# A change to a kernel

A Trainium2 kernel in Tile for eight cores. Each change is traced through the code before it is run; then its result is given, and at the end why.

## The inputs

From the reference program:

~~~python
kernel_name = 'mk_xattn_seq_d2_seqx_r2_c2e7a7'
~~~

The reference program's inputs, by name, type and shape, before any split over the cores:

~~~text
x: bfloat16 [16, 256, 2048]
ctx_4096: bfloat16 [16, 256, 2048]
mask_Bx1x4096_ff1: bfloat16 [16, 1, 2048]
L0_xattn_Wq: bfloat16 [256, 256]
L0_xattn_bq: bfloat16 [256]
L0_xattn_Wk: bfloat16 [256, 256]
L0_xattn_bk: bfloat16 [256]
L0_xattn_Wv: bfloat16 [256, 256]
L0_xattn_bv: bfloat16 [256]
L0_xattn_Wo: bfloat16 [256, 256]
L0_xattn_bo: bfloat16 [256]
L0_xattn_gn_w: bfloat16 [256]
L0_xattn_gn_b: bfloat16 [256]
L1_xattn_W_in: bfloat16 [768, 256]
L1_xattn_b_in: bfloat16 [768]
L1_xattn_W_out: bfloat16 [256, 256]
L1_xattn_b_out: bfloat16 [256]
~~~

## The kernel

This version passes the check below.

~~~python
import concourse.bass as bass
from concourse import mybir
from concourse.libnrt import PhysicalAddress, get_dma_mask_from_physical, logical_to_physical_core_id
from concourse.masks import make_identity
I32 = mybir.dt.int32
BF = mybir.dt.bfloat16
F32 = mybir.dt.float32
AF = mybir.ActivationFunctionType
ALU = mybir.AluOpType
AX = mybir.AxisListType
ET = mybir.EngineType
PSUM = bass.MemoryType.PSUM
CORES = ("core_a", "core_b", "hbm")
L = 2048
EPS = 1e-5
NEG = -1e30
LIMIT = 75.0
def input_shard_spec():
    return {"x": (CORES, None, None), "ctx_4096": (CORES, None, None),
            "mask_Bx1x4096_ff1": (CORES, None, None)}
def kernel(tc, ins, outs):
    nc = tc.nc
    out = outs[0]
    with (
        tc.tile_pool(name="const", bufs=1) as cp,
        tc.tile_pool(name="land_dram", bufs=1, space=bass.MemoryType.DRAM) as dp,
        tc.tile_pool(name="mm", bufs=3, space=PSUM) as pmm,
        tc.tile_pool(name="gr", bufs=1, space=PSUM) as pgr,
        tc.tile_pool(name="sc", bufs=1, space=PSUM) as psc,
        tc.tile_pool(name="av", bufs=1, space=PSUM) as pav,
    ):
        K = Kern(tc, nc, ins, out, cp, pmm, psc, pav)
        K.pgr = pgr
        with tc.tile_pool(name="land", bufs=1) as lp, tc.tile_pool(name="main", bufs=1) as mp:
            K.mp = mp
            K.loads()
            land = {}
            for r in range(1, 8):
                for k in range(4):
                    if r >= 6 and k < 2 or (r, k) == (5, 0):
                        land[r, k] = dp.tile([128, L], BF, name=f"land{r}_{k}")
                    else:
                        land[r, k] = lp.tile([128, L], BF, name=f"land{r}_{k}")
            with tc.collective(replica_groups=[list(range(8))], shared_outs=[t[:] for t in land.values()], sems=28) as cc:
                K.cc, K.land = cc, land
                with tc.manual_schedule(engines={ET.PE, ET.Activation, ET.DVE, ET.Pool}):
                    K.run()
class Kern:
    def __init__(self, tc, nc, ins, out, cp, pmm, psc, pav):
        self.tc, self.nc, self.ins, self.out = tc, nc, ins, out
        self.cp, self.pmm, self.psc, self.pav = cp, pmm, psc, pav
        self.nmm, self.gram_done = 0, False
    def mm(self, shape, dt=F32):
        self.nmm += 1
        if self.gram_done and self.nmm % 4 == 0:
            return self.pgr.tile(shape, dt, name="pg", tag="pg")
        return self.pmm.tile(shape, dt, name="mm", tag="mm")
    def t(self, shape, dt, tag, bufs=1):
        return self.mp.tile(shape, dt, name=tag, tag=tag, bufs=bufs)
    def loads(self):
        nc, cp, ins = self.nc, self.cp, self.ins
        ld = nc.sync.dma_start
        self.B, self.C, self.xo = [dict(), dict()], {}, []
        self.make_consts()
        for b in range(2):
            B = self.B[b]
            B["y"] = self.t([128, 2, L], BF, "y", 2)
            B["xo"] = [self.t([128, L], BF, f"xo{j}", 2) for j in range(2)]
            self.xo.append(B["xo"])
            B["acc"] = self.t([128, 48], F32, "acc", 2)
            B["st"] = self.t([128, 32], F32, "st", 2)
            B["bd"] = self.t([128, 4], F32, "bd", 2)
            B["yT"] = {}
        self.offs, tot = {}, 0
        order = ("L1_xattn_b_in", "L0_xattn_bq", "L0_xattn_bk", "L0_xattn_bv", "L0_xattn_bo", "L0_xattn_gn_w", "L1_xattn_b_out")
        for nm in order:
            self.offs[nm] = tot
            tot += ins[nm].shape[0]
        self.vec = cp.tile([1, tot], BF, name="vec")
        def ctx(b, n):
            sl = slice(512 * n, 512 * n + 512)
            ld(out=self.B[b]["y"][:, :, sl], in_=ins["ctx_4096"][b, :, sl].rearrange("(t p) l -> p t l", p=128))
        def weight(pool, nm, nb):
            w = pool.tile([128, nb, 256], BF, name="n" + nm, tag="n" + nm)
            ld(out=w[:], in_=ins[nm].rearrange("(t p) c -> p t c", p=128))
            return w
        def vecload(nm):
            n, o = ins[nm].shape[0], self.offs[nm]
            ld(out=self.vec[0:1, o:o + n], in_=ins[nm].rearrange("(o n) -> o n", o=1))
        win = self.win = self.t([128, 6, 256], BF, "win")
        ld(out=win[:], in_=ins["L1_xattn_W_in"].rearrange("(t p) c -> p t c", p=128))
        ctx(0, 0)
        vecload("L1_xattn_b_in")
        for n in range(1, 4):
            ctx(0, n)
        self.nat = {nm: weight(self.mp, nm, 2) for nm in ("L0_xattn_Wk", "L0_xattn_Wq")}
        vecload("L0_xattn_bq")
        vecload("L0_xattn_bk")
        for nm in ("L0_xattn_Wo", "L1_xattn_W_out"):
            self.nat[nm] = weight(self.mp, nm, 2)
        self.Wv0 = weight(cp, "L0_xattn_Wv", 2)
        for j in range(2):
            ld(out=self.xo[0][j][:], in_=ins["x"][0, 128 * j:128 * j + 128, :])
        for nm in ("L0_xattn_bv", "L0_xattn_bo", "L0_xattn_gn_w", "L1_xattn_b_out"):
            vecload(nm)
        self.mrows = self.t([32, 128], BF, "mrows")
        ld(out=self.mrows[:], in_=ins["mask_Bx1x4096_ff1"].rearrange("b o (t p) -> (b o t) p", p=128))
        for n in range(4):
            ctx(1, n)
        for j in range(2):
            ld(out=self.xo[1][j][:], in_=ins["x"][1, 128 * j:128 * j + 128, :])
    def make_consts(self):
        nc, cp = self.nc, self.cp
        self.zero = cp.tile([128, 512], BF, name="zero")
        nc.vector.memset(self.zero[:], 0.0)
        self.ident = cp.tile([128, 128], BF, name="ident")
        make_identity(nc, self.ident[:])
        self.one = cp.tile([1, 128], BF, name="one")
        nc.vector.memset(self.one[:], 1.0)
        self.ones32 = cp.tile([128, 128], F32, name="ones32")
        nc.vector.memset(self.ones32[:], 1.0)
        self.avg = cp.tile([128, 128], F32, name="avg")
        nc.vector.memset(self.avg[:], 1.0 / (256.0 * L))
        self.negm = cp.tile([128, 128], F32, name="negm")
        nc.vector.memset(self.negm[:], NEG)
        for j in range(4):
            nc.vector.memset(self.negm[32 * j:32 * j + 32, 32 * j:32 * j + 32], 0.0)
        self.mhalf = cp.tile([128, 2], F32, name="mhalf")
        nc.vector.memset(self.mhalf[:], -0.5)
        self.vt = [cp.tile([128, 4, 8, 33], BF, name=f"v{i}") for i in range(2)]
        for v in self.vt:
            nc.gpsimd.memset(v[:, :, :, 32:33], 1.0)
        self.yTt = [cp.tile([128, 4, 258], BF, name=f"yT{i}") for i in range(2)]
        for v in self.yTt:
            nc.gpsimd.memset(v[:, :, 256:257], 1.0)
        self.hm, self.onesb = cp.tile([128, 4], BF, name="hm"), cp.tile([128, 128], BF, name="onesb")
        nc.gpsimd.memset(self.hm[:], 0.0)
        for r in range(4):
            nc.gpsimd.memset(self.hm[32 * r:32 * r + 32, r:r + 1], 1.0)
        nc.gpsimd.memset(self.onesb[:], 1.0)
        nc.scalar.activation(self.mhalf[:, 0:1], self.ones32[:, 0:1], AF.Copy, scale=-0.5)
    def trw(self, dst, srcs):
        nc = self.nc
        ps = self.mm([128, 2, 512], BF)
        n = 0
        for src, blks in srcs:
            for bk in blks:
                for ct in range(2):
                    nc.tensor.transpose(ps[:, ct, 128 * n:128 * n + 128], src[:, bk, 128 * ct:128 * ct + 128], self.ident[:])
                n += 1
        nc.vector.tensor_copy(dst[:, 0, :], ps[:, 0, 0:128 * n])
        nc.scalar.copy(dst[:, 1, :], ps[:, 1, 0:128 * n])
    def setup_in(self):
        nc, cp = self.nc, self.cp
        self.WinT = cp.tile([128, 2, 768], BF, name="WinT")
        self.trw(self.WinT[:, :, 0:512], [(self.win, range(4))])
        self.trw(self.WinT[:, :, 512:768], [(self.win, range(4, 6))])
        self.cols = cp.tile([128, 10], F32, name="cols")
        ps = self.pav.tile([128, 2, 512], F32, name="av", tag="av")[:, 0, :]
        for j in range(2):
            nc.tensor.matmul(ps[:, j:j + 1], self.vec[0:1, 128 * j:128 * j + 128], self.one[0:1, 0:1], start=True, stop=True)
        nc.vector.tensor_copy(self.cols[:, 0:2], ps[:, 0:2])
    def setup_qk(self):
        cp = self.cp
        self.WqkT = cp.tile([128, 2, 512], BF, name="WqkT")
        self.trw(self.WqkT[:], [(self.nat["L0_xattn_Wq"], range(2)), (self.nat["L0_xattn_Wk"], range(2))])
        self.bkL = cp.tile([1, 256], F32, name="bkL")
        ak = self.offs["L0_xattn_bk"]
        self.nc.vector.tensor_scalar(self.bkL[:], self.vec[0:1, ak:ak + 256], float(L), None, op0=ALU.mult)
    def setup_o(self):
        nc, cp, vec, offs = self.nc, self.cp, self.vec, self.offs
        Wo = cp.tile([128, 2, 512], BF, name="WoT")
        self.trw(Wo[:], [(self.nat["L0_xattn_Wo"], range(2)), (self.nat["L1_xattn_W_out"], range(2))])
        self.WoT, self.WoutT = Wo[:, :, 0:256], Wo[:, :, 256:512]
        cols = [("L0_xattn_bv", 0), ("L0_xattn_bo", 0), ("L0_xattn_gn_w", 0), ("L1_xattn_b_in", 512)]
        ps = self.mm([128, 64])
        for i, (nm, o) in enumerate(cols):
            for j in range(2):
                a = offs[nm] + o + 128 * j
                nc.tensor.matmul(ps[:, 2 * i + j:2 * i + j + 1], vec[0:1, a:a + 128], self.one[0:1, 0:1], start=True, stop=True)
        nc.vector.tensor_copy(self.cols[:, 2:10], ps[:, 0:8])
        self.bv0c = cp.tile([128, 2], BF, name="bv0c")
        nc.vector.tensor_copy(self.bv0c[:], self.cols[:, 2:4])
    def setup_out(self):
        nc, cp = self.nc, self.cp
        pm = self.mm([128, 1024], BF)
        nc.tensor.transpose(pm[:, 0:32], self.mrows[:], self.ident[0:32, 0:32])
        self.maskc = cp.tile([128, 32], F32, name="maskc")
        nc.vector.tensor_copy(self.maskc[:], pm[:, 0:32])
        eq = self.t([128, 32], F32, "eq")
        nc.vector.tensor_scalar(eq[:], self.maskc[:], 1.0, None, op0=ALU.is_equal)
        self.mok = cp.tile([128, 2], F32, name="mok")
        nc.vector.tensor_reduce(self.mok[:], eq[:].rearrange("p (b t) -> p b t", b=2), axis=AX.X, op=ALU.min)
    def run(self):
        q = self
        wm = q.psc.tile([128, 2, 512], F32, name="sc", tag="sc")
        for _ in range(9):
            q.nc.tensor.matmul(wm[:, 0, :], q.zero[:, 0:128], q.zero[:], start=True, stop=True)
        q.pgt = q.pgr.tile([128, 512], F32, name="pg", tag="pg")
        q.setup_in()
        q.yt(0, 0)
        q.qk(0, 0)
        q.yt(0, 1)
        q.sqr(0, 0)
        q.qk(0, 1)
        q.sqr(0, 1)
        q.gr(0, 0)
        q.vproj(0)
        q.gr(0, 1)
        q.bd1(0)
        q.yt(0, 2)
        q.bd2(0)
        fill = [
            "gr 0 2,yt 0 3|setup_qk|gr 0 3,gevac 0|setup_o|ch1 0|",
            "ch2 0|yt 1 0|ch3 0|gr 1 0,yt 1 1|ch3b 0|gr 1 1",
            "ch4 0|yt 1 2|ch5 0|gr 1 2|o 0 0|o 0 1",
            "o 0 2|yt 1 3|o 0 3|gr 1 3,gevac 1|stats 0|ch1 1",
            "setup_out|z 0 0|ch2 1|z 0 1|guard 0|ch3 1,z 0 2",
            "z 0 3,ch3b 1|guard_b 0|flag 0,finish 0|scale 0,ch4 1||ch5 1",
            "o 1 0|o 1 1|o 1 2|o 1 3||",
            "stats 1|guard 1|znq 1 0|znq 1 1,zsq 1 0 0||zsq 1 0 1,zsq 1 1 0",
        ]
        def do(tasks):
            for t in tasks.split(","):
                if t:
                    nm, *a = t.split()
                    getattr(q, nm)(*[int(v) for v in a])
        for s in range(8):
            f = fill[s].split("|")
            if s < 7:
                q.qk(s + 1, 0)
            if 0 < s < 7:
                q.bd2(s)
            do(f[0])
            if s == 7:
                q.bd2(s)
            if s < 7:
                q.sqr(s + 1, 0)
            q.scav(s, 0)
            do(f[1])
            if s < 7:
                q.qk(s + 1, 1)
            do(f[2])
            if s < 7:
                q.sqr(s + 1, 1)
            q.scav(s, 1)
            do(f[3])
            if s < 7:
                q.vproj(s + 1)
            do(f[4])
            if s > 0:
                q.tr(s - 1)
            do(f[5])
            if s < 7:
                q.bd1(s + 1)
        q.scav(8, 0)
        q.scav(8, 1)
        q.znq(1, 2)
        q.tr(7, (0,))
        q.tr(7, (1,))
        q.zsq(1, 1, 1)
        q.zsq(1, 2)
        q.guard_b(1)
        q.zmm(1, 3)
        q.flag(1)
        q.zst(1, 3)
        q.zsq(1, 3)
        q.finish(1)
        q.scale(1)
    def yt(self, b, g):
        nc, PE, B = self.nc, self.nc.tensor, self.B[b]
        B["yT"][g] = yT = self.yTt[g % 2]
        ps = self.mm([128, 4, 256], BF)
        for i in range(4):
            lt = 4 * g + i
            for ct in range(2):
                PE.transpose(ps[:, i, 128 * ct:128 * ct + 128], B["y"][:, ct, 128 * lt:128 * lt + 128], self.ident[:])
        (nc.vector.tensor_copy if g % 2 else nc.scalar.copy)(yT[:, :, 0:256], ps[:])
    def gr(self, b, g):
        PE, B = self.nc.tensor, self.B[b]
        if g == 0:
            B["pg"] = self.pgt
            PE.matmul(B["pg"][:], self.zero[:, 0:128], self.zero[:], start=True, stop=False, skip_group_check=True)
        pg, yT = B["pg"], B["yT"][g]
        for i in range(4):
            last = g == 3 and i == 3
            PE.matmul(pg[:, 0:257], yT[:, i, 0:128], yT[:, i, 0:257], start=False, stop=last, skip_group_check=True)
            PE.matmul(pg[:, 257:386], yT[:, i, 128:256], yT[:, i, 128:257], start=False, stop=last, skip_group_check=True)
    def gevac(self, b):
        V, B = self.nc.vector, self.B[b]
        pg = B["pg"]
        B["G"] = G = self.t([128, 2, 256], BF, "G")
        B["sc"] = sc = self.t([128, 2], BF, "sc")
        if b == 1:
            self.nmm, self.gram_done = 0, True
        V.tensor_copy(G[:, 0, :], pg[:, 0:256])
        self.nc.scalar.copy(G[:, 1, 128:256], pg[:, 257:385])
        V.tensor_copy(sc[:, 0:1], pg[:, 256:257])
        V.tensor_copy(sc[:, 1:2], pg[:, 385:386])
    def ch1(self, b):
        PE, V, B = self.nc.tensor, self.nc.vector, self.B[b]
        G, sc = B["G"], B["sc"]
        pt = self.mm([128, 1024], BF)
        PE.transpose(pt[:, 0:128], G[:, 0, 128:256], self.ident[:])
        V.tensor_copy(G[:, 1, 0:128], pt[:, 0:128])
        pr = self.mm([1, 512])
        for k in range(2):
            PE.matmul(pr[:], sc[:, k:k + 1], self.WqkT[:, k, :], start=(k == 0), stop=(k == 1))
        B["rows"] = rows = self.t([1, 512], BF, "rows")
        self.nc.scalar.copy(rows[:, 0:256], pr[:, 0:256])
        V.tensor_tensor(rows[:, 256:512], pr[:, 256:512], self.bkL[:], op=ALU.add)
    def ch2(self, b):
        PE, B = self.nc.tensor, self.B[b]
        ph = self.mm([128, 2, 256])
        for m in range(2):
            for k in range(2):
                PE.matmul(ph[:, m, :], B["G"][:, k, 128 * m:128 * m + 128], self.WqkT[:, k, 256:512], start=(k == 0), stop=(k == 1))
        B["H"] = H = self.t([128, 2, 256], BF, "H")
        self.nc.scalar.copy(H[:], ph[:])
    def ch3(self, b):
        PE, V, S, B = self.nc.tensor, self.nc.vector, self.nc.scalar, self.B[b]
        H, rows, st = B["H"], B["rows"], B["st"]
        p0 = self.mm([128, 2, 128])
        aq, ak = self.offs["L0_xattn_bq"], self.offs["L0_xattn_bk"]
        for j in range(2):
            sl = slice(128 * j, 128 * j + 128)
            for k in range(2):
                PE.matmul(p0[:, j, :], self.WqkT[:, k, sl], H[:, k, sl], start=(k == 0), stop=False)
            PE.matmul(p0[:, j, :], self.vec[0:1, aq + 128 * j:aq + 128 * j + 128], rows[:, 256 + 128 * j:384 + 128 * j], start=False, stop=False)
            PE.matmul(p0[:, j, :], rows[:, sl], self.vec[0:1, ak + 128 * j:ak + 128 * j + 128], start=False, stop=True)
        s0 = self.t([128, 2, 128], F32, "s0")
        V.scalar_tensor_tensor(s0[:], in0=p0[:], scalar=1.0 / 16.0, in1=self.negm[:].unsqueeze(1).broadcast_to([128, 2, 128]), op0=ALU.mult, op1=ALU.add)
        V.tensor_reduce(st[:, 0:2], s0[:], axis=AX.X, op=ALU.max, negate=True)
        B["A0"] = A0 = self.t([128, 2, 128], BF, "A0")
        for j in range(2):
            S.activation(A0[:, j, :], s0[:, j, :], AF.Exp, bias=st[:, j:j + 1], accum_out=st[:, 2 + j:3 + j])
    def ch3b(self, b):
        V, B = self.nc.vector, self.B[b]
        A0, st = B["A0"], B["st"]
        V.reciprocal(st[:, 4:6], st[:, 2:4])
        V.tensor_tensor(A0[:], A0[:], st[:, 4:6].unsqueeze(2).broadcast_to([128, 2, 128]), op=ALU.mult)
    def ch4(self, b):
        PE, B = self.nc.tensor, self.B[b]
        A0 = B["A0"]
        p1 = self.mm([128, 2, 256])
        for j in range(2):
            PE.matmul(p1[:, j, :], A0[:, j, :], self.WoT[:, j, :], start=True, stop=True)
        B["T1"] = T1 = self.t([128, 2, 256], BF, "T1")
        self.nc.scalar.copy(T1[:], p1[:])
    def ch5(self, b):
        PE, V, B = self.nc.tensor, self.nc.vector, self.B[b]
        T1, st = B["T1"], B["st"]
        p2 = self.mm([128, 2, 256])
        for j in range(2):
            for k in range(2):
                PE.matmul(p2[:, j, :], self.Wv0[:, k, 128 * j:128 * j + 128], T1[:, k, :], start=(k == 0), stop=(k == 1))
        B["MT"] = MT = self.t([128, 2, 256], BF, "MT", 2)
        self.nc.scalar.copy(MT[:], p2[:])
        p3 = self.mm([128, 2])
        for j in range(2):
            for k in range(2):
                PE.matmul(p3[:, j:j + 1], T1[:, k, 128 * j:128 * j + 128], self.bv0c[:, k:k + 1], start=(k == 0), stop=(k == 1))
        V.tensor_tensor(st[:, 6:8], p3[:], self.cols[:, 4:6], op=ALU.add)
    def qk(self, s, j):
        b, n = divmod(s, 4)
        PE, V, S, B = self.nc.tensor, self.nc.vector, self.nc.scalar, self.B[b]
        sl = slice(512 * n, 512 * n + 512)
        if j == 0:
            self.C[s] = dict(q=self.t([128, 2, 512], BF, "q", 2), k=self.t([128, 2, 512], BF, "k", 2))
        C = self.C[s]
        for w, nm in ((0, "q"), (256, "k")):
            ps = self.mm([128, 512])
            for k in range(2):
                PE.matmul(ps[:], self.WinT[:, k, w + 128 * j:w + 128 * j + 128], B["y"][:, k, sl], start=(k == 0), stop=(k == 1))
            if w == 0:
                V.tensor_scalar(C[nm][:, j, :], ps[:], self.cols[:, j:j + 1], None, op0=ALU.add)
            else:
                S.copy(C[nm][:, j, :], ps[:])
    def sqr(self, s, j):
        G, C = self.nc.gpsimd, self.C[s]
        m = self.t([128, 2, 512], BF, "sq", 2)
        for a, nm in enumerate("qk"):
            v = C[nm][:, j, :]
            (self.nc.vector if s == 0 else G).tensor_tensor(m[:, a], v, v, op=ALU.mult)
        if j == 0:
            (self.nc.vector if s == 0 else G).tensor_tensor(m[:, :, 0:256], m[:, :, 0:256], m[:, :, 256:512], op=ALU.add)
        C.setdefault("sq", []).append(m)
    def bd1(self, s):
        V, PE, C = self.nc.vector, self.nc.tensor, self.C[s]
        st = C["st"] = self.gram_done
        ps = (self.mm([128, 52]) if self.gram_done else self.pgt[:, 400 + 56 * (s % 2):452 + 56 * (s % 2)])
        C["bp"] = ps[:, 48:49]
        ps = ps[:, 0:48].rearrange("p (n r) -> p n r", r=4)
        n = 0
        for j in range(2):
            for a in range(2):
                for h in range(4 if j else 2):
                    PE.matmul(ps[:, n, :], C["sq"][j][:, a, 128 * h:128 * h + 128], self.hm[:], start=st, stop=True, skip_group_check=not st)
                    n += 1
        f = self.t([128, 1], F32, "bdm", 2)
        V.tensor_reduce(f[:], ps[:, 0:n].rearrange("p n r -> p (n r)"), axis=AX.X, op=ALU.max)
        C["fb"] = fb = self.t([128, 1], BF, "bdf", 2)
        V.tensor_scalar(fb[:], f[:], LIMIT * 32.0 ** 0.5, None, op0=ALU.is_le)
    def bd2(self, s):
        C, n = self.C[s], s % 4
        ps = C["bp"]
        self.nc.tensor.matmul(ps, self.onesb[:], C["fb"][:], start=C["st"], stop=True, skip_group_check=not C["st"])
        self.nc.vector.tensor_scalar(self.B[s // 4]["bd"][:, n:n + 1], ps, 127.5, 32.0 ** -0.5, op0=ALU.is_ge, op1=ALU.mult)
    def vproj(self, s):
        b, n = divmod(s, 4)
        PE, V, B, C = self.nc.tensor, self.nc.vector, self.B[b], self.C[s]
        C["v"] = v = self.vt[s % 2]
        for i in range(2):
            ps = self.mm([128, 2, 8, 32])
            for u in range(2):
                lt = 4 * n + 2 * i + u
                for k in range(2):
                    PE.matmul(ps[:, u], B["y"][:, k, 128 * lt:128 * lt + 128], self.WinT[:, k, 512:768], start=(k == 0), stop=(k == 1))
            (V.tensor_copy if i else self.nc.scalar.copy)(v[:, 2 * i:2 * i + 2, :, 0:32], ps[:])
    def scav(self, s, g):
        nc, PE, V, S = self.nc, self.nc.tensor, self.nc.vector, self.nc.scalar
        av = s > 0
        if av:
            Cp = self.C[s - 1]
            if s == 8 and g == 1:
                pa = self.psc.tile([128, 2, 512], F32, name="sc", tag="sc")
            else:
                pa = self.pav.tile([128, 2, 512], F32, name="av", tag="av")
            def phase(ph):
                for h in range(8):
                    et, gg, r = h // 4, (h % 4) // 2, h % 2
                    for c in range(2):
                        u = c ^ ph
                        i = 2 * g + u
                        PE.matmul(pa[64 * c:64 * c + 64, u, 33 * h:33 * h + 33], Cp["P"][gg][64 * c:64 * c + 64, r, et, i, :],
                                  Cp["v"][64 * c:64 * c + 64, i, h, :], start=True, stop=True)
            phase(0)
        if s < 8:
            C = self.C[s]
            ps = self.psc.tile([128, 2, 2, 4, 64], F32, name="sc", tag="sc")
            for et in range(2):
                for i in range(4):
                    for c in range(2):
                        t0 = 128 * i + 64 * c
                        for r in range(2):
                            h = 2 * g + r
                            PE.matmul(ps[64 * c:64 * c + 64, r, et, i, :], C["k"][32 * h:32 * h + 32, et, t0:t0 + 64],
                                      C["q"][32 * h:32 * h + 32, et, t0:t0 + 64], start=True, stop=True)
            p = self.t([128, 2, 2, 4, 64], BF, "P", 4)
            S.activation(p[:], ps[:], AF.Exp, scale=self.B[s // 4]["bd"][:, s % 4:s % 4 + 1])
            C.setdefault("P", []).append(p)
        if av:
            phase(1)
            b, n = divmod(s - 1, 4)
            pav = pa[:, :, 0:264].rearrange("p u (h d) -> p u h d", h=8)
            if "an" not in Cp:
                Cp["an"] = self.t([128, 4, 8, 32], BF, "an", 2)
            rc = self.t([128, 2, 8], F32, "rc", 2)
            V.reciprocal(rc[:], pav[:, :, :, 32])
            V.tensor_tensor(Cp["an"][:, 2 * g:2 * g + 2], pav[:, :, :, 0:32], rc[:].unsqueeze(3).broadcast_to([128, 2, 8, 32]), op=ALU.mult)
    def tr(self, s, halves=None):
        PE, C = self.nc.tensor, self.C[s]
        if "aT" not in C:
            C["aT"] = self.t([128, 2, 512], BF, "attnT", 4)
        aT = C["aT"]
        tiles = range(4) if halves is None else range(2 * halves[0], 2 * halves[0] + 2)
        ps = self.mm([128, 2, 512], BF)
        for i in tiles:
            for et in range(2):
                PE.transpose(ps[:, et, 128 * i:128 * i + 128], C["an"][:, i, 4 * et:4 * et + 4, :].rearrange("p h d -> p (h d)"), self.ident[:])
        cs = slice(128 * tiles[0], 128 * tiles[-1] + 128)
        self.nc.scalar.copy(aT[:, :, cs], ps[:, :, cs])
    def o(self, b, n):
        PE, V, S, B = self.nc.tensor, self.nc.vector, self.nc.scalar, self.B[b]
        xo, acc, MT = B["xo"], B["acc"], B["MT"]
        sl = slice(512 * n, 512 * n + 512)
        pp = []
        for j in range(2):
            ps = self.mm([128, 512])
            for k in range(2):
                PE.matmul(ps[:], MT[:, k, 128 * j:128 * j + 128], xo[k][:, sl], start=(k == 0), stop=(k == 1))
            pp.append(ps)
        for j in range(2):
            V.scalar_tensor_tensor(xo[j][:, sl], in0=pp[j][:], scalar=B["st"][:, 6 + j:7 + j], in1=xo[j][:, sl], op0=ALU.add, op1=ALU.add,
                                   accum_out=acc[:, 4 * j + n:4 * j + n + 1])
            junk = self.t([128, 512], BF, "junk", 2)
            S.activation(junk[:], xo[j][:, sl], AF.Square, accum_out=acc[:, 8 + 4 * j + n:9 + 4 * j + n])
    def stats(self, b):
        nc, V, B = self.nc, self.nc.vector, self.B[b]
        pst = self.mm([128, 16])
        nc.tensor.matmul(pst[:], self.avg[:], B["acc"][:, 0:16], start=True, stop=True)
        B["g"] = g = self.t([128, 16], F32, "g", 2)
        V.tensor_reduce(g[:, 0:2], pst[:].rearrange("p (s m) -> p s m", s=2), axis=AX.X, op=ALU.add)
        V.scalar_tensor_tensor(g[:, 2:3], in0=g[:, 0:1], scalar=-1.0, in1=g[:, 0:1], op0=ALU.mult, op1=ALU.mult)
        V.scalar_tensor_tensor(g[:, 3:4], in0=g[:, 1:2], scalar=EPS, in1=g[:, 2:3], op0=ALU.add, op1=ALU.add)
        nc.gpsimd.tensor_tensor(g[:, 4:5], g[:, 3:4], self.mhalf[:, 0:1], op=ALU.pow)
        nc.gpsimd.tensor_scalar(g[:, 6:8], self.cols[:, 6:8], g[:, 4:5], None, op0=ALU.mult)
    def z(self, b, n, sq=True):
        self.zmm(b, n)
        self.zst(b, n)
        if sq:
            self.zsq(b, n)
    def znq(self, b, n):
        self.z(b, n, False)
    def zmm(self, b, n):
        PE, aT = self.nc.tensor, self.C[4 * b + n]["aT"]
        self.zp = []
        for j in range(2):
            ps = self.mm([128, 512])
            for et in range(2):
                PE.matmul(ps[:], self.WoutT[:, et, 128 * j:128 * j + 128], aT[:, et, :], start=(et == 0), stop=(et == 1))
            self.zp.append(ps)
    def zst(self, b, n):
        V, B = self.nc.vector, self.B[b]
        xo, acc, g = B["xo"], B["acc"], B["g"]
        sl = slice(512 * n, 512 * n + 512)
        for j in range(2):
            V.scalar_tensor_tensor(xo[j][:, sl], in0=xo[j][:, sl], scalar=g[:, 6 + j:7 + j], in1=self.zp[j][:], op0=ALU.mult, op1=ALU.add,
                                   accum_out=acc[:, 24 + 4 * j + n:25 + 4 * j + n])
    def zsq(self, b, n, *js):
        S, B = self.nc.scalar, self.B[b]
        xo, acc = B["xo"], B["acc"]
        sl = slice(512 * n, 512 * n + 512)
        for j in js or range(2):
            junk = self.t([128, 512], BF, "junk", 2)
            S.activation(junk[:], xo[j][:, sl], AF.Square, scale=L ** -0.5, accum_out=acc[:, 32 + 4 * j + n:33 + 4 * j + n])
    def guard(self, b):
        V, B = self.nc.vector, self.B[b]
        w = self.t([128, 2], F32, "gw", 2)
        V.tensor_reduce(w[:, 0:1], B["bd"][:], axis=AX.X, op=ALU.min)
        V.scalar_tensor_tensor(w[:, 1:2], in0=w[:, 0:1], scalar=0.0, in1=self.mok[:, b:b + 1], op0=ALU.is_gt, op1=ALU.mult)
        B["gw"] = w
    def guard_b(self, b):
        ps = self.mm([1, 1])
        self.nc.tensor.matmul(ps[:], self.ones32[:, 0:1], self.B[b]["gw"][:, 1:2], start=True, stop=True)
        f = self.t([1, 1], I32, "flag", 2)
        self.nc.vector.tensor_copy(f[:], ps[:])
        self.B[b]["flag"] = f
    def flag(self, b):
        self.B[b]["good"] = self.nc.values_load(self.B[b]["flag"][0:1, 0:1], engines=[ET.PE, ET.Activation, ET.DVE, ET.SP, ET.Pool],
                                                min_val=0, max_val=128)
    def finish(self, b):
        tc, good = self.tc, self.B[b]["good"]
        with tc.If(good < 128, preferred_fallthrough_block=False):
            self.fallback(b)
        self.znorm(b)
    def fallback(self, b):
        nc, tc, PE, V, S, B = self.nc, self.tc, self.nc.tensor, self.nc.vector, self.nc.scalar, self.B[b]
        xo, acc, g, MT, t = B["xo"], B["acc"], B["g"], B["MT"], self.t
        for j in range(2):
            nc.sync.dma_start(out=xo[j][:], in_=self.ins["x"][b, 128 * j:128 * j + 128, :])
        bm, bh = t([128, 4], BF, "fbm"), t([128, 2], BF, "fbh")
        V.memset(bm[:], 0.0)
        V.memset(bh[:], 0.0)
        for r in range(4):
            V.memset(bm[32 * r:32 * r + 32, r:r + 1], 1.0)
            V.memset(bh[32 * r:32 * r + 32, r // 2:r // 2 + 1], 1.0)
        bv1b = t([128, 2, 128], BF, "fbv")
        for j in range(2):
            V.tensor_scalar(bv1b[:, j, :], self.ones32[:], self.cols[:, 8 + j:9 + j], None, op0=ALU.mult)
        pc = self.mm([128, 256])
        for j in range(2):
            PE.matmul(pc[:], bv1b[:, j, :], self.WoutT[:, j, :], start=(j == 0), stop=False)
        a = self.offs["L1_xattn_b_out"]
        PE.matmul(pc[:], self.one[0:1, 0:128], self.vec[0:1, a:a + 256], start=False, stop=True)
        c2 = t([1, 256], BF, "fc2")
        V.tensor_copy(c2[:], pc[0:1, :])
        with tc.For_i(0, 16, 1) as it:
            col = bass.ds(it * 128, 128)
            y, x = t([128, 2, 128], BF, "fy"), t([128, 2, 128], BF, "fx")
            V.tensor_copy(y[:], B["y"][:, :, col])
            for j in range(2):
                V.tensor_copy(x[:, j, :], xo[j][:, col])
            mrow, mcol = t([1, 128], BF, "fmr"), t([128, 1], F32, "fmc")
            nc.sync.dma_start(out=mrow[:], in_=self.ins["mask_Bx1x4096_ff1"][b, :, col])
            V.tensor_copy(mcol[:], self.maskc[:, bass.ds(it + 16 * b, 1)])
            neg, m1 = t([1, 128], BF, "fneg"), t([1, 128], BF, "fm1")
            V.tensor_scalar(neg[:], mrow[:], 0.0, -1e9 * 32.0 ** 0.5, op0=ALU.is_le, op1=ALU.mult)
            V.tensor_scalar(m1[:], mrow[:], -1.0, None, op0=ALU.add)
            q = t([128, 2, 128], BF, "fq")
            big = t([128, 6, 256], BF, "win")
            kz = big[:, 0:4, :].rearrange("p a b -> p (a b)").rearrange("p (e h l) -> p e h l", e=2, h=4)
            p = big[:, 4:6, :].rearrange("p a b -> p (a b)").rearrange("p (h l) -> p h l", h=8)
            for j in range(2):
                for w in (0, 256):
                    ps = self.mm([128, 128])
                    for kk in range(2):
                        PE.matmul(ps[:], self.WinT[:, kk, w + 128 * j:w + 128 * j + 128], y[:, kk, :], start=(kk == 0), stop=(kk == 1))
                    if w == 0:
                        V.tensor_scalar(q[:, j, :], ps[:], self.cols[:, j:j + 1], None, op0=ALU.add)
                    else:
                        V.tensor_tensor(kz[:, j], ps[:].unsqueeze(1).broadcast_to([128, 4, 128]),
                                        bm[:].unsqueeze(2).broadcast_to([128, 4, 128]), op=ALU.mult)
            ps = self.mm([128, 8, 64])
            for c in range(2):
                cs = slice(64 * c, 64 * c + 64)
                PE.matmul(ps[cs], self.one[0:1, 0:64], neg[0:1, cs].unsqueeze(1).broadcast_to([1, 8, 64]),
                          start=True, stop=False, skip_group_check=True)
                for et in range(2):
                    PE.matmul(ps[cs, 4 * et:4 * et + 4, :], q[:, et, cs], kz[:, et, :, cs], start=False, stop=(et == 1), skip_group_check=True)
            mx, sm = t([128, 8], F32, "fmx"), t([128, 8], F32, "fsm")
            V.tensor_reduce(mx[:], ps[:], axis=AX.X, op=ALU.max)
            e = t([128, 8, 64], F32, "fe")
            V.tensor_tensor(e[:], ps[:], mx[:].unsqueeze(2).broadcast_to([128, 8, 64]), op=ALU.subtract)
            S.activation(e[:], e[:], AF.Exp, scale=32.0 ** -0.5)
            V.tensor_reduce(sm[:], e[:], axis=AX.X, op=ALU.add)
            V.reciprocal(sm[:], sm[:])
            V.tensor_scalar(sm[:], sm[:], mcol[:], None, op0=ALU.mult)
            V.tensor_tensor(p, e[:], sm[:].unsqueeze(2).broadcast_to([128, 8, 64]), op=ALU.mult)
            vd = t([128, 2, 256], BF, "nL0_xattn_Wk").rearrange("p c (a h d) -> p c a h d", a=4, h=2)
            y2 = t([128, 2, 256], BF, "nL0_xattn_Wq").rearrange("p k (c h l) -> p k c h l", c=2, h=2)
            V.tensor_copy(y2, y[:].rearrange("p k (c l) -> p k c l", c=2).unsqueeze(3).broadcast_to([128, 2, 2, 2, 64]))
            for c in range(2):
                pv = self.mm([128, 256])
                for kk in range(2):
                    PE.matmul(pv[:], y2[:, kk, c].rearrange("p h l -> p (h l)"), self.WinT[:, kk, 512:768], start=(kk == 0), stop=(kk == 1))
                V.tensor_tensor(vd[:, c], pv[:].rearrange("p (a h d) -> p a h d", a=4, h=2),
                                bh[:].unsqueeze(1).unsqueeze(3).broadcast_to([128, 4, 2, 32]), op=ALU.mult)
            pt = self.mm([128, 4, 128], BF)
            for a in range(4):
                PE.transpose(pt[:, a, :], p[:, 2 * a:2 * a + 2, :].rearrange("p h k -> p (h k)"), self.ident[:])
            pT = t([128, 2, 256], BF, "nL0_xattn_Wo").rearrange("p e (a l) -> p (e a) l", a=2)
            V.tensor_copy(pT, pt[:])
            an = t([128, 256], BF, "fan")
            for c in range(2):
                cs = slice(64 * c, 64 * c + 64)
                pa = self.mm([128, 4, 64])
                for a in range(4):
                    PE.matmul(pa[cs, a, :], pT[:, a, cs], vd[:, c, a].rearrange("p h d -> p (h d)"), start=True, stop=True)
                V.tensor_copy(an[cs, :], pa[cs].rearrange("p a d -> p (a d)"))
            pt = self.mm([128, 2, 128], BF)
            for et in range(2):
                PE.transpose(pt[:, et, :], an[:, 128 * et:128 * et + 128], self.ident[:])
            aT = t([128, 2, 128], BF, "faT")
            V.tensor_copy(aT[:], pt[:])
            o = t([128, 2, 128], BF, "fo")
            for j in range(2):
                js = slice(128 * j, 128 * j + 128)
                po = self.mm([128, 128])
                for kk in range(2):
                    PE.matmul(po[:], MT[:, kk, js], x[:, kk, :], start=(kk == 0), stop=(kk == 1))
                V.scalar_tensor_tensor(o[:, j, :], in0=po[:], scalar=B["st"][:, 6 + j:7 + j], in1=x[:, j, :], op0=ALU.add, op1=ALU.add)
                pz = self.mm([128, 128])
                for et in range(2):
                    PE.matmul(pz[:], self.WoutT[:, et, js], aT[:, et, :], start=(et == 0), stop=False)
                PE.matmul(pz[:], c2[0:1, js], m1[0:1, :], start=False, stop=True)
                V.scalar_tensor_tensor(xo[j][:, col], in0=o[:, j, :], scalar=g[:, 6 + j:7 + j], in1=pz[:], op0=ALU.mult, op1=ALU.add)
        V.memset(acc[:, 24:40], 0.0)
        for j in range(2):
            V.tensor_reduce(acc[:, 24 + 4 * j:25 + 4 * j], xo[j][:], axis=AX.X, op=ALU.add)
            S.activation(B["y"][:, j, :], xo[j][:], AF.Square, scale=L ** -0.5, accum_out=acc[:, 32 + 4 * j:33 + 4 * j])
    def znorm(self, b):
        nc, V, B = self.nc, self.nc.vector, self.B[b]
        a = B["acc"]
        B["w"] = w = self.t([128, 16], F32, "w", 2)
        V.tensor_reduce(w[:, 0:4], a[:, 24:40].rearrange("p (j n) -> p j n", j=4), axis=AX.X, op=ALU.add)
        V.scalar_tensor_tensor(w[:, 4:6], in0=w[:, 0:2], scalar=-1.0 / (L * L), in1=w[:, 0:2], op0=ALU.mult, op1=ALU.mult)
        V.scalar_tensor_tensor(w[:, 6:8], in0=w[:, 4:6], scalar=EPS, in1=w[:, 2:4], op0=ALU.add, op1=ALU.add)
        nc.gpsimd.tensor_tensor(w[:, 8:10], w[:, 6:8], self.mhalf[:], op=ALU.pow)
        V.tensor_scalar(w[:, 10:12], w[:, 0:2], 1.0 / L, None, op0=ALU.mult)
    def scale(self, b):
        V, xo, w = self.nc.vector, self.B[b]["xo"], self.B[b]["w"]
        for j in range(2):
            for sl in (slice(0, L // 2), slice(L // 2, L)) if j == 0 else (slice(0, L),):
                V.tensor_scalar(xo[j][:, sl], xo[j][:, sl], w[:, 10 + j:11 + j], w[:, 8 + j:9 + j], op0=ALU.subtract, op1=ALU.mult)
        self.exchange(b)
    def exchange(self, b):
        nc, tc, cc, land, out = self.nc, self.tc, self.cc, self.land, self.out
        xo = self.xo[b]
        for arm in tc.SwitchCoreId([ET.Pool, ET.SP], n=256):
            me = arm.logical % 8
            base = arm.logical - me
            ph = [logical_to_physical_core_id(base + r, arm.node_id_4, trn_type="TRN2") for r in range(8)]
            if me == 0:
                cc.wait_entry_barrier(synchronizes=[land[1, 0][:]])
                for j in range(2):
                    k = 2 * b + j
                    rows = slice(128 * j, 128 * j + 128)
                    for sl in (slice(0, L // 2), slice(L // 2, L)) if j == 0 else (slice(0, L),):
                        nc.sync.dma_start(out=out[b, rows, sl], in_=xo[j][:, sl])
                    for r in range(1, 8):
                        cc.wait_inc(cc.sems[4 * (r - 1) + k], bin(get_dma_mask_from_physical(ph[r], ph[0])).count("1"), acquire=[land[r, k][:]])
                for j in range(2):
                    k = 2 * b + j
                    rows = slice(128 * j, 128 * j + 128)
                    for r in range(1, 8):
                        nc.sync.dma_start(out=out[2 * r + b, rows, :], in_=land[r, k][:])
            else:
                pa = PhysicalAddress.from_phys(ph[0], node_id=arm.node_id_4)
                mask = get_dma_mask_from_physical(arm.pa.phys, ph[0])
                for j in range(2):
                    k = 2 * b + j
                    cc.remote_dma(land[me, k][:], xo[j][:], remote_sem=cc.sems[4 * (me - 1) + k], pid=pa.pnc, routing_id=pa.rid, dma_engine_mask=mask)
~~~

## The check

Each version is built for the chip and then run in the instruction-level simulator with its race detector on. The run must end, and the outputs must be finite and agree with the reference within bounds. A version can fail by a data race, a semaphore race, a deadlock, NaN or inf, wrong values, a read of memory that it has not written, or a refusal by the build. The simulator fills memory that was never written with NaN and refuses most reads of bytes that still belong to an earlier tile. Tile gives a tile its slot at its first write; tiles of one tag take their slots in the order in which the code first writes them, while other ready work may be reordered; a deadlock over slots is found when the kernel is built.

## Change 1, to the kernel above

~~~diff
--- before.py
+++ after.py
@@ -215,8 +215,8 @@
             "ch2 0|yt 1 0|ch3 0|gr 1 0,yt 1 1|ch3b 0|gr 1 1",
             "ch4 0|yt 1 2|ch5 0|gr 1 2|o 0 0|o 0 1",
             "o 0 2|yt 1 3|o 0 3|gr 1 3,gevac 1|stats 0|ch1 1",
-            "setup_out|z 0 0|ch2 1|z 0 1|guard 0|ch3 1,z 0 2",
-            "z 0 3,ch3b 1|guard_b 0|flag 0,finish 0|scale 0,ch4 1||ch5 1",
+            "setup_out,guard 0|z 0 0|ch2 1,guard_b 0|z 0 1||ch3 1,z 0 2,flag 0",
+            "z 0 3,ch3b 1||finish 0|scale 0,ch4 1||ch5 1",
             "o 1 0|o 1 1|o 1 2|o 1 3||",
             "stats 1|guard 1|znq 1 0|znq 1 1,zsq 1 0 0||zsq 1 0 1,zsq 1 1 0",
         ]
@@ -250,9 +250,12 @@
             do(f[4])
             if s > 0:
                 q.tr(s - 1)
-            do(f[5])
+            if s != 5:
+                do(f[5])
             if s < 7:
                 q.bd1(s + 1)
+            if s == 5:
+                do(f[5])
         q.scav(8, 0)
         q.scav(8, 1)
         q.znq(1, 2)
~~~

### Trace

1. The diff.
   - `fill[4]` field 0 gains `guard 0` after `setup_out` (tile `gw`, reads `bd` and `mok`), field 2 gains `guard_b 0` (one `mm()` tile, tile `flag`), field 4 empties, field 5 gains `flag 0` (a register load on five engines).
   - `fill[5]` loses `guard_b 0` from field 1 and `flag 0` from field 2.
   - In the loop, for s=5 only, `do(f[5])`, here `ch5 1`, moves behind `q.bd1(s + 1)`, that is `bd1(6)`. This touches the tags `mm` (3 slots) and `pg` (1 slot).

2. Are the inputs of the earlier `guard 0` written? It reads `B["bd"][:]`, four columns, written by `bd2(0)` to `bd2(3)`; the last runs in trip s=3. `self.mok` is written by `setup_out`, which stands first in the same field. `gw` then feeds `guard_b`. All writers precede; this closes.

3. Is `flag 0` after its source and before `finish 0`? `guard_b 0` writes `flag` in field 2 of s=4, `flag 0` loads it in field 5, and `finish 0` uses `good` in field 2 of s=5. Between them the `flag` tag (2 slots) gets no other tile. `z 0 3` still precedes `finish 0`, so `acc` columns 24 to 39 are complete. Closes.

4. Does `ch5 1` still follow `ch4 1` and precede its readers? `ch4 1` is field 3 of s=5; `o 1 0`, which reads `MT` and `st[:, 6:8]`, is field 0 of s=6. Data order holds. `p3` is a [128, 2] tile filled after `start=True`, as before.

5. Which PSUM slots do the moved calls take? `mm()` does `self.nmm += 1`, and with `gram_done` a count divisible by 4 goes to `pg`, `bufs=1`. `gevac 1` in s=3 sets `nmm` to 0. Counting from there:
   - s=3: `vproj(4)` 1,2; `stats 0` 3; `tr(2)` 4; `ch1 1` 5,6; `bd1(4)` 7.
   - s=4: `qk(5,0)` 8,9; `setup_out` 10; `z 0 0` 11,12; `qk(5,1)` 13,14; `ch2 1` 15; `guard_b 0` 16; `z 0 1` 17,18; `vproj(5)` 19,20; `tr(3)` 21; `ch3 1` 22; `z 0 2` 23,24; `bd1(5)` 25.
   - s=5: `qk(6,0)` 26,27; `z 0 3` 28,29; `qk(6,1)` 30,31.

6. `finish 0` traces `fallback`: `pc` 1, then one trace of the `For_i` body: q/k projections 4, scores 1, `pv` 2, `pt` 1, `pa` 2, `pt` 1, `po` and `pz` 4. That is 16, so the count reaches 47. Then `ch4 1` 48 (`pg`), `vproj(6)` 49,50, `tr(4)` 51.

7. Now the new order: `bd1(6)` is call 52, divisible by 4, so its tile is in `pg`. `ch5 1` takes 53 (`p2`) and 54 (`p3`). Trip s=6 starts with `q.qk(s + 1, 0)`: the q tile is 55 and the k tile is 56, again `pg`. Only afterwards comes `if 0 < s < 7: q.bd2(s)`.

8. Can call 56 get the slot while `bd1(6)`'s tile lives? `bd1` stores `C["bp"] = ps[:, 48:49]`, a view of that tile. `bd2(6)` has PE write it (`matmul(ps, self.onesb[:], ...)`) and DVE read it. The tile is therefore released only after `bd2(6)`. With one `pg` slot, the k projection's first matmul of `qk(7,0)` must wait for that release.

9. Could the tensor engine run `bd2(6)` first? Both are PE instructions inside `tc.manual_schedule(engines={ET.PE, ...})`, and the code issues the `qk` matmuls ahead of `bd2`. In that fixed order the later matmul cannot pass the blocked one. The cycle is: `qk(7,0)` k matmul waits for release of tile 52; the release waits for `bd2(6)`, queued behind that matmul.

10. Does the same counting clear the old code, as a check on the numbers? There `guard_b` is call 29 or so inside s=5 rather than 16, with the same total by `finish`. `ch5 1` takes 52 and 53, `bd1(6)` takes 54 in `mm`, and `qk(7,0)` takes 55 and 56; tile 52 is `p2`, freed by its scalar copy. No cycle, so the move of `ch5` makes it.

11. Later places: `bd1(7)` is call 70, followed by `stats 1` at 71 and then `bd2(7)`; harmless. The register load and guard moves bring no fault. The forecast is a slot deadlock on `pg` between `bd1(6)` and `bd2(6)`, certain from the counts and met at build.

Verdict before the run: it deadlocks (chance of passing: 4 in 100).

### Result

The version deadlocked.

~~~text
concourse.bass_interp.DeadlockException: Deadlock detected!
Tile pg_3558 (needed by I-3559, InstMatmult from kernel.py::377) is waiting for a slot of tag 'pg' (without tag= or offset=, a tile's tag is its name) of pool 'gr' (bufs=1); all of that tag's slots are held by pg_3522.
If the tiles on a line above must be live at the same time, raise bufs= for their tag or give some of them another tag.
Core 0, ins I-3560, InstMatmult from kernel.py::377 deadlocked waiting for instruction I-3559, InstMatmult from kernel.py::377 to start in instruction I-3560
Core 0, ins I-3561, InstTensorCopy from kernel.py::381 deadlocked waiting for instruction I-3560, InstMatmult from kernel.py::377 to complete in instruction I-3561
Core 0, ins I-3562, InstMatmult from kernel.py::410 deadlocked waiting for instruction I-3560, InstMatmult from kernel.py::377 to start in instruction I-3562
Core 0, ins I-3563, InstTensorScalarPtr from kernel.py::411 deadlocked waiting for instruction I-3562, InstMatmult from kernel.py::410 to complete in instruction I-3563
Core 0, ins I-3565, InstMatmult from kernel.py::484 deadlocked waiting for instruction I-3562, InstMatmult from kernel.py::410 to start in instruction I-3565
Core 0, ins I-3566, InstMatmult from kernel.py::484 deadlocked waiting for instruction I-3565, InstMatmult from kernel.py::484 to start in instruction I-3566
Core 0, ins I-3568, InstMatmult from kernel.py::484 deadlocked waiting for instruction I-3565, InstMatmult from kernel.py::484 to start in instruction I-3568
Core 0, ins I-3569, InstMatmult from kernel.py::484 deadlocked waiting for instruction I-3568, InstMatmult from
~~~

## Trying a fix

Steps 7 to 9 found it: pg_3522 is `bd1(6)`'s tile, pg_3558 the k tile of `qk(7,0)`, I-3559 its first matmul, and I-3562 is `bd2(6)`, stuck behind it. Trip s=6 must issue `bd2(6)` before that projection, which keeps `ch5 1` behind `bd1(6)`.

~~~diff
--- before.py
+++ after.py
@@ -228,7 +228,9 @@
         for s in range(8):
             f = fill[s].split("|")
+            if s == 6:
+                q.bd2(s)
             if s < 7:
                 q.qk(s + 1, 0)
-            if 0 < s < 7:
+            if 0 < s < 6:
                 q.bd2(s)
             do(f[0])
~~~

`bd2(6)` needs only `fb`, made by DVE in `bd1(6)`, so it can end and free `pg` before call 56. It makes no `mm()` call, so no later count moves: `bd1(5)` is 25 and `bd1(7)` is 70, both in `mm`, and 53 to 55 fill its three slots with tiles freed by their own copies. The remaining risk is a fault in the early `flag 0` load that the build error hid; it looks small. Chance of passing: 93 in 100.

The patched version passed the check.

The pass confirms that issuing `bd2(6)` ahead of `qk(7,0)` cures the fault, and that the early `flag 0` hid no fault the check finds; the patched version was not run on a chip. All of change 1 stays. Given up is the overlap of the q projection, which did not need the `pg` slot, with the DVE work behind `fb`. With `ch5 1` put after `bd2(6)` in trip s=6, by the counts the k tile would be call 54, in `mm`.

## Why change 1 failed

The deciding rule comes from code and message: a one-slot tag cannot serve a tile whose predecessor is still to be accessed by an instruction that stands, in the same engine's fixed order, behind the new tile's first write, as the PE write in `bd2(6)` did here. Before the change `ch5 1` drew its two tiles first, so `bd1(6)` was call 54 and lay in `mm`, away from the one `pg` slot.

On a chip. The build stops while the instructions are being ordered, so no program exists and nothing reaches a chip.

The trace in hindsight. Steps 7 to 9 hold, and so do the counts in steps 5 and 6 that they rest on. In step 10's old order `guard_b` is exactly call 29.

The message settles step 9's order question: the `bd2` matmul stands behind the qk matmuls. Steps 2, 3 and 11 cleared the earlier `guard`, `guard_b` and `flag`; the patched version keeps those moves and passes.

To carry over. When a change reorders tasks that draw PSUM tiles by a shared call counter, recount the calls. Where a tile lands in a tag whose slots are all held, check that no remaining use of the tile to be released waits, by engine order or by data, behind the new tile's first write; uses through views such as `C["bp"]` count.
